# A change to a kernel

A Trainium2 kernel in raw Bass. Each change is traced through the code before it is run; then its result is given, and at the end why.

## The inputs

From the reference program:

~~~python
kernel_name = 'mk_vit_tower_d2_tok_img512_r4_bbe458'
~~~

The reference program's inputs, by name, type and shape:

~~~text
x: float32 [128, 3, 224, 224]
L0_tok_W: float32 [128, 2352]
L0_tok_b: float32 [128]
L0_tok_class_token: float32 [1, 128]
L0_tok_pos_embed: float32 [65, 128]
L0_attn_Wqkv: float32 [128, 1536]
L0_attn_bqkv: float32 [1536]
L0_attn_Wout: float32 [512, 128]
L0_attn_bout: float32 [128]
L0_attn_alphas_raw: float32 [3, 8]
L0_ffn_router_w: float32 [64, 128]
L0_ffn_w1: float32 [512, 128]
L0_ffn_b1: float32 [512]
L0_ffn_w2: float32 [128, 512]
L0_ffn_b2: float32 [128]
L1_attn_W_qkv: float32 [128, 2048]
L1_attn_W_out: float32 [1024, 128]
L1_attn_b_out: float32 [128]
L1_ffn_gate_w: float32 [128, 8]
L1_ffn_gate_b: float32 [8]
L1_ffn_w1: float32 [8, 128, 256]
L1_ffn_b1: float32 [8, 256]
L1_ffn_w2: float32 [8, 256, 128]
L1_ffn_b2: float32 [8, 128]
~~~

## The kernel

This version passes the check below. Parts that the changes do not touch are left out, as marked.

~~~python
import concourse.bass as bass
from concourse import mybir
from contextlib import ExitStack
FP32 = mybir.dt.float32
U32 = mybir.dt.uint32
BF16 = mybir.dt.bfloat16
ALU = mybir.AluOpType
ACT = mybir.ActivationFunctionType
AX = mybir.AxisListType
P = 128
D = 128
GRID = 8
PATCHES = GRID * GRID
SEQ = PATCHES + 1
# ... lines 15 to 18 left out
H, DH = 8, 64
INNER = H * DH
CH = INNER // P
SCALE = DH ** -0.5
ORDER = 3
# ... lines 24 to 27 left out
BANK = 512
# ... lines 29 to 31 left out
        self.index, self.slot = index, slot
def pipelined(eng, items, unroll, depth, lag, step):
    groups, lead = items // unroll, -(-(depth + lag) // unroll)
    assert lead < groups
    def group(g, fixed):
        for j in range(unroll):
            def at(s, j=j):
                slot = (j - s) % unroll
                if fixed:
                    i = g * unroll + j - s
                    return At(i, slot) if 0 <= i < items else None
                return At(g * unroll + (j - s), slot)
            step(j, at)
    for g in range(lead):
        group(g, True)
    with eng.Fori(lead, groups) as g:
        group(g, False)
    for g in range(groups, -(-(items + depth) // unroll)):
        group(g, True)
def stage_scope(nc):
    ctx = ExitStack()
    def sb(name, shape, dt=FP32):
        return ctx.enter_context(nc.sbuf_tensor(name, shape, dt))
    def sem(name):
        return ctx.enter_context(nc.semaphore(name))
    return ctx, sb, sem
def load_constants(nc, pairs):
    ctx, sb, sem = stage_scope(nc)
    with ctx:
        loaded = sem("constants_loaded")
        block = ctx.enter_context(nc.Block())
        @block.sync
        def _(sp):
            for dst, src in pairs:
                sp.dma_start(dst, src).then_inc(loaded, 16)
            sp.wait_ge(loaded, 16 * len(pairs))
def patch_embed(nc, images, x_main, x_tail, h, ps, w_tok, b_tok, pos, cls):
# ... lines 69 to 72 left out
    ctx, sb, sem = stage_scope(nc)
    with ctx:
        xb = sb("x_chunk", [P, 2, KT + 1, n])
        x_in = [[sem(f"x_in_{s}_{i}") for i in range(pieces)] for s in range(2)]
# ... lines 77 to 79 left out
        block = ctx.enter_context(nc.Block())
        @block.sync
        def _(sp):
            def step(j, at):
                a = at(0)
                if a:
                    if not (isinstance(a.index, int) and a.index < 2):
                        sp.wait_ge(tok_ps, a.index - 1)
                    for i in range(pieces):
                        sp.dma_start(xb[:, a.slot, i * kp:(i + 1) * kp, :],
                                     x_main[bass.ds(a.index, 1), :, i * kp:(i + 1) * kp, :]
                                     .rearrange("o p k n -> (o p) k n")).then_inc(x_in[a.slot][i], 16)
                    sp.dma_start(xb[0:KR, a.slot, KT, :],
                                 x_tail[bass.ds(a.index, 1), :, :]
                                 .rearrange("o p n -> (o p) n")).then_inc(x_in[a.slot][pieces - 1], 16)
            pipelined(sp, chunks, 2, 0, 2, step)
        @block.tensor
        def _(pe):
# ... lines 98 to 116 left out
        def _(dve):
            hv = h[:, :].rearrange("p (b t) -> p b t", t=SEQ)
            nc.vector.tensor_scalar(hv[:, :, 0], pos[:, 0:1].to_broadcast([P, images]), cls[:, 0:1],
                                    None, ALU.mult).then_inc(cls_done, 1)
            def step(j, at):
                a = at(0)
                if a:
                    dve.wait_ge(tok_ps, a.index + 1)
                    out = h[:, bass.ds(a.index * (CHUNK_IMAGES * SEQ), CHUNK_IMAGES * SEQ)]\
                        .rearrange("p (b t) -> p b t", t=SEQ)[:, :, 1:SEQ]
                    nc.vector.scalar_tensor_tensor(
                        out=out, in0=ps[:, a.slot, :].rearrange("p (b t) -> p b t", t=PATCHES),
                        scalar=b_tok[:, 0:1],
                        in1=pos[:, 1:SEQ].unsqueeze(1).to_broadcast([P, CHUNK_IMAGES, PATCHES]),
                        op0=ALU.add, op1=ALU.mult).then_inc(tok_done, 1)
            pipelined(dve, chunks, 2, 0, 2, step)
def layer_norm(nc, tag, tokens, h, xn, ps, mean_w):
# ... lines 134 to 142 stand in the diff
        mean_ps = sem(f"mean_ps_{tag}")
# ... lines 144 to 225 stand in the diff
        inv = sb(f"inv_sum_{tag}", [SEQ, 4, H])
# ... lines 227 to 255 stand in the diff
        r_sb = [s(f"r{n}_sb") for n in range(order)]
# ... lines 257 to 278 stand in the diff
                    since(pool, v_ps, a.index, 4, 1)
                    if not masked:
                        since(pool, w_ps, a.index, 4, 1)
                    nc.gpsimd.tensor_copy(xs[:, a.slot:a.slot + 2, :].rearrange("p a t -> p (a t)"),
# ... lines 283 to 302 stand in the diff
                    nc.gpsimd.tensor_tensor(cv[:, 1, a.slot % 2], tv[:, 1, a.slot % 2],
                                            va[:, 0, a.slot], ALU.add).then_inc(c_done[1], 1)
                a = at(2)
                if a:
                    pool.wait_ge(v_sb, a.index + 1)
# ... lines 308 to 320 stand in the diff
                    since(act, s_ps, a.index, 4, 1)
                for n, c in enumerate((m, CH + m)):
                    last = nc.scalar.activation(
                        qk[:, a.slot // 2, c, :], ps[:, 4 + m % 2, n * PAIR:(n + 1) * PAIR],
                        ACT.Identity, bias=b_qk[:, c:c + 1] if b_qk is not None else 0.0)
                last.then_inc(qk_sb, 1)
            def step(j, at):
                a = at(0)
                if a and j % 2 == 0:
# ... lines 330 to 361 stand in the diff
                    since(act, o_ps, a.index - a.slot % 2, 4, 1)
                    nc.scalar.activation(
# ... lines 364 to 375 stand in the diff
                    since(dve, c_done[n], a.index, 2)
                    dst = tv[:, n, a.slot % 2]
                else:
                    since(dve, x_ps, a.index, 2)
                    dst = res[:, a.slot % 2].rearrange("p (h d) -> p h d", d=DH)
                if n == 0:
                    src = ps[0:SEQ, 6:8, 0:CH * (DH + 1)]\
                        .rearrange("p b (c d) -> p b c d", d=DH + 1)[:, :, :, 0:DH]
                    last = nc.vector.tensor_tensor(natural(dst), src, natural(over_d(factor)), ALU.mult)
                else:
                    src = ps[0:SEQ, 5 + n, :].rearrange("p (h d) -> p h d", d=DH)
# ... lines 387 to 399 stand in the diff
                        inv[:, a.slot, :].rearrange("p (c b) -> p b c", b=2),
                        ps[0:SEQ, 6:8, 0:CH * (DH + 1)]
                        .rearrange("p b (c d) -> p b c d", d=DH + 1)[:, :, :, DH]).then_inc(inv_done, 1)
# ... lines 403 to 459 stand in the diff
        @block.tensor
        def _(pe):
            def project_qk(a, m, at):
                pe.wait_ge(xs_copied, a.index + 2)
                if m < 2:
                    if m == 0:
                        if at(OS):
                            pe.wait_ge(o_added, at(OS).index + 2)
                        elif at(3):
                            pe.wait_ge(v_sb, at(3).index + 1)
                    elif at(XS + 1):
                        pe.wait_ge(x_sb, at(XS + 1).index + 1)
                else:
                    pe.wait_ge(qk_sb, 2 * a.index + m - 1)
                for n, c in enumerate((m, CH + m)):
                    last = nc.tensor.matmul(ps[:, 4 + m % 2, n * PAIR:(n + 1) * PAIR],
# ... lines 476 to 478 left out
                last.then_inc(qk_ps, 1)
            def product(n, a):
                for hd in range(H):
# ... lines 482 to 488 left out
                    last = nc.tensor.matmul(out, et[:, a.slot, b, c, :], rhs, start=True, stop=True)
                last.then_inc(r_ps[n], 1)
            def step(j, at):
                even = j % 2 == 0
                a = at(OS)
                if a and even:
                    pe.wait_ge(x_sb, a.index + 2)
                    if at(3):
                        pe.wait_ge(v_sb, at(3).index + 1)
                    elif not (isinstance(a.index, int) and a.index < 2):
# ... lines 499 to 520 stand in the diff
                    project_qk(a, 0, at)
                    project_qk(a, 1, at)
# ... lines 523 to 532 stand in the diff
                        cols = slice((a.slot % 2) * SEQ, (a.slot % 2 + 1) * SEQ)
                        last = nc.tensor.matmul(ps[0:SEQ, b, c * SEQ:(c + 1) * SEQ],
                                                qk[rows, a.slot // 2, c, cols],
                                                qk[rows, a.slot // 2, CH + c, cols],
                                                start=True, stop=True)
                    last.then_inc(s_ps, 1)
                a = at(0)
# ... lines 540 to 556 stand in the diff
                        elif at(OS):
                            pe.wait_ge(o_added, at(OS).index + 2)
                    else:
                        since(pe, v_sb, a.index, 1)
                    nc.tensor.matmul(ps[0:SEQ, 4, :], xs[:, a.slot, :], w_qkv[:, 2 * INNER:3 * INNER],
# ... lines 562 to 583 stand in the diff
                if a:
                    pe.wait_ge(r_sb[-1], a.index + 1)
                    if even and at(0):
                        pe.wait_ge(qk_sb, 2 * at(0).index + 4)
                    else:
                        since(pe, x_sb, a.index, 1)
                    for c in range(CH):
                        last = nc.tensor.transpose(ps[:, 5, c * SEQ:(c + 1) * SEQ],
                                                   res[:, a.slot % 2, c * P:(c + 1) * P],
                                                   ident[0:SEQ, 0:SEQ])
                    last.then_inc(x_ps, 1)
            pipelined(pe, images, 4, OS, 4, step)
def route_with_capacity(nc, tokens, xn, ps, router, expert_ids, before, all_ones, ident, gate_all):
    n = P if tokens % P == 0 else 104
    SL = 2
    ctx, sb, sem = stage_scope(nc)
    with ctx:
# ... lines 601 to 608 left out
        inv = sb("inv_sum_r", [P, SL, 1])
        first = sb("first_choice", [P, SL, E0])
        both = sb("both_choices", [P, SL, E0], BF16)
# ... lines 612 to 625 left out
        block = ctx.enter_context(nc.Block())
        D_ = 2
        def since(eng, sm, index, lag):
            if not (isinstance(index, int) and index < lag):
                eng.wait_ge(sm, index - lag + 1)
# ... lines 631 to 635 left out
        def _(pool):
            def step(j, at):
                a = at(0)
                if a:
                    since(pool, l_ps, a.index, SL)
                    nc.gpsimd.tensor_copy(xs[:, a.slot, :], xn[:, bass.ds(a.index * n, n)])\
                        .then_inc(copied, 1)
            pipelined(pool, tokens // n, SL, D_, SL, step)
        @block.tensor
        def _(pe):
# ... lines 646 to 669 left out
        def _(act):
            def step(j, at):
# ... lines 672 to 681 left out
                if a:
                    act.wait_ge(bc_ps, a.index + 1)
                    nc.scalar.activation(gate_all[:, bass.ds(a.index * n, n)], ps[:, 4 + a.slot, 0:n],
                                         ACT.Copy).then_inc(bc_done, 1)
            pipelined(act, tokens // n, SL, D_, SL, step)
        @block.vector
        def _(dve):
            nc.vector.memset(carry[:, :], 0.0).then_inc(carry_set, 1)
            def step(j, at):
                a = at(0)
                if a:
# ... lines 693 to 695 left out
                    nc.vector.max(top[0:n, sl, :], logits(sl)).then_inc(top_done, 1)
# ... lines 697 to 703 left out
                    nc.vector.tensor_copy(idf[0:n, sl, :], idx[0:n, sl, 0:2]).then_inc(idf_done, 1)
# ... lines 705 to 709 left out
                    nc.vector.scalar_tensor_tensor(out=both[0:n, sl, :], in0=expert_ids[0:n, :],
                                                   scalar=idf[0:n, sl, 1:2], in1=first[0:n, sl, :],
                                                   op0=ALU.is_equal, op1=ALU.add).then_inc(both_done, 1)
                a = at(1)
                if a:
# ... lines 715 to 723 left out
                    nc.vector.scalar_tensor_tensor(out=kept[0:n, sl, :], in0=count[0:n, sl, :],
                                                   scalar=float(CAPACITY), in1=both[0:n, sl, :],
                                                   op0=ALU.is_lt, op1=ALU.mult).then_inc(kept_done, 1)
# ... lines 727 to 743 left out
    ctx, sb, sem = stage_scope(nc)
# ... lines 745 to 749 left out
        block = ctx.enter_context(nc.Block())
        def since(eng, sm, index, lag):
            if not (isinstance(index, int) and index < lag):
                eng.wait_ge(sm, index - lag + 1)
# ... lines 754 to 774 left out
        def _(act):
            def step(j, at):
                a = at(0)
                if a:
                    since(act, y_ps, a.index, 2)
                    for c in range(C):
                        act.wait_ge(up_ps, C * a.index + c + 1)
                        nc.scalar.activation(g1[:, a.slot, c, :], ps[:, c, 0:n], ACT.Gelu,
                                             bias=b1[:, c:c + 1]).then_inc(g_done, 1)
            pipelined(act, tokens // n, 2, 1, 2, step)
        @block.vector
        def _(dve):
            def step(j, at):
                a = at(1)
                if a:
                    cols = bass.ds(a.index * n, n)
                    dve.wait_ge(y_ps, a.index + 1)
                    nc.vector.scalar_tensor_tensor(out=y[:, a.slot, :], in0=ps[:, 4 + a.slot, 0:n],
                                                   scalar=b2[:, 0:1], in1=gate_all[:, cols],
                                                   op0=ALU.add, op1=ALU.mult).then_inc(y_done, 1)
                    dve.wait_ge(y_done, a.index + 1)
                    nc.vector.tensor_tensor(h[:, cols], h[:, cols], y[:, a.slot, :], ALU.add)\
                        .then_inc(h_done, 1)
            pipelined(dve, tokens // n, 2, 1, 2, step)
def dense_mixture(nc, tokens, h, xn, ps, ident, gate_w, gate_b, expert_ids, w1, b1, w2, b2, out):
# ... lines 800 to 803 left out
    ctx, sb, sem = stage_scope(nc)
    with ctx:
# ... lines 806 to 830 left out
        block = ctx.enter_context(nc.Block())
# ... lines 832 to 834 left out
        def since(eng, sm, index, lag, per=1):
            if not (isinstance(index, int) and index < lag):
                eng.wait_ge(sm, index * per - (lag - 1) * per)
# ... lines 838 to 842 left out
        def _(sp):
            def step(j, at):
                a = at(2)
                if a:
                    sp.wait_ge(acc_done, E1 * a.index + E1)
                    sp.dma_start(out[bass.ds(a.index * n, n), :], acc[0:n, a.slot, :])\
                        .then_inc(stored[a.slot], 16)
            pipelined(sp, tokens // n, SL, D_, SL, step)
            for i in range(SL):
                sp.wait_ge(stored[i], 16 * len(range(i, tokens // n, SL)))
        @block.gpsimd
        def _(pool):
            def step(j, at):
                a = at(0)
                if a:
                    since(pool, l_ps, a.index, SL)
                    since(pool, base_ps, a.index, SL)
                    cols = bass.ds(a.index * n, n)
                    nc.gpsimd.tensor_copy(xs[:, a.slot, :], xn[:, cols])
                    nc.gpsimd.tensor_copy(hs[:, a.slot, :], h[:, cols]).then_inc(copied, 1)
            pipelined(pool, tokens // n, SL, D_, SL, step)
        @block.tensor
        def _(pe):
            def up(a, b):
# ... lines 867 to 874 left out
                last.then_inc(hid_ps, 1)
            def down(a, b):
# ... lines 877 to 885 left out
                last.then_inc(y_ps, 1)
# ... lines 887 to 917 left out
        def _(act):
            def relu(a, b):
# ... lines 920 to 922 left out
                for i in range(HB):
                    c = b * HB + i
                    last = nc.scalar.activation(hid[:, a.slot, c, :], ps[:, b % 2, i * P:i * P + n],
                                                ACT.Relu, bias=b1[:, c:c + 1])
                last.then_inc(hid_sb, 1)
# ... lines 928 to 952 left out
        def _(dve):
            def step(j, at):
                a = at(0)
                if a:
                    i, sl = a.index, a.slot
# ... lines 958 to 969 left out
                    nc.vector.tensor_tensor(gap[0:n, sl, :], top[0:n, sl, 1:2], top[0:n, sl, 0:1],
                                            ALU.subtract).then_inc(gap_done, 1)
# ... lines 972 to 984 left out
                    nc.vector.tensor_tensor(wt[0:n, sl, :], wt[0:n, sl, :], first[0:n, sl, :],
                                            ALU.add).then_inc(wt_done, 1)
                    assert done[0] == STEPS
                a = at(1)
                if a:
                    i, sl = a.index, a.slot
                    dve.wait_ge(wt_done, i + 1)
                    dve.wait_ge(base_sb, i + 1)
                    for e in range(E1):
                        if e % 4 == 0:
                            dve.wait_ge(y_ps, 2 * i + e // 4 + 1)
                        if e:
                            dve.wait_ge(acc_done, E1 * i + e)
                        nc.vector.scalar_tensor_tensor(
                            out=acc[0:n, sl, :], in0=ps[0:n, 2 + e // 4, (e % 4) * D:(e % 4 + 1) * D],
# ... lines 1000 to 1021 stand in the diff
    with ctx:
        ps = ctx.enter_context(nc.psum_tensor("ps", [P, 8, BANK], FP32))
        S = {}
        pairs = []
        for name, (ap, shape) in A.items():
            if name in ("x_main", "x_tail"):
                continue
            S[name] = ctx.enter_context(nc.sbuf_tensor(f"s_{name}", shape,
                                                       BF16 if name in ("before", "all_ones") else FP32))
            pairs.append((S[name][tuple(slice(None) for _ in shape)], ap))
        h = ctx.enter_context(nc.sbuf_tensor("h", [P, tokens], FP32))
        xn = ctx.enter_context(nc.sbuf_tensor("xn", [P, tokens], FP32))
# ... lines 1034 to 1046 stand in the diff
                                S["all_ones"], S["ident"], gate_all)
            shared_mlp(nc, tokens, h, xn, ps, S["f0_w1"], S["f0_b1"], S["f0_w2"], S["f0_b2"], gate_all)
        layer_norm(nc, "a1", tokens, h, xn, ps, mean_w)
        attention(nc, "a1", images, h, xn, ps, S["ident"], S["a1_wqkv"], S["a1_wout"], S["a1_bout"],
                  1, w_dist=w_dist, dist=S["dist"])
# ... lines 1052 to 1066 stand in the diff
           L1_ffn_gate_b, L1_ffn_w1, L1_ffn_b1, L1_ffn_w2, L1_ffn_b2):
    import math
    import numpy as np
    import ml_dtypes
    import concourse.bacc as bacc
    from concourse.bass_utils import run_bass_kernel_spmd
    a = np.asarray
    images = x.shape[0]
# ... lines 1075 to 1086 left out
    def repeated(v, rows):
        return np.broadcast_to(a(v)[None], (rows,) + a(v).shape)
# ... lines 1089 to 1091 left out
    dist = np.exp(-np.abs(place[None, :] - place[:, None]) / np.float32(math.e))
    dist = (dist / dist.sum(-1)).T
    rank = np.arange(P)
    data = {
        "x_main": rows[:, :KT * P].reshape(chunks, KT, P, n).transpose(0, 2, 1, 3),
        "x_tail": rows[:, KT * P:],
        "w_tok": w_tok,
        "b_tok": a(L0_tok_b)[:, None],
        "pos": a(L0_tok_pos_embed).T,
# ... lines 1101 to 1107 stand in the diff
        "f0_router": a(L0_ffn_router_w).T,
        "f0_w1": a(L0_ffn_w1).T,
        "f0_b1": a(L0_ffn_b1).reshape(F0 // P, P).T,
        "f0_w2": chunk_rows(a(L0_ffn_w2).T),
        "f0_b2": a(L0_ffn_b2)[:, None],
# ... lines 1113 to 1125 left out
        "expert_ids": np.tile(np.arange(E0, dtype=np.float32), (P, 1)),
# ... lines 1127 to 1140 left out
~~~

## The check

Each version is built for the chip and then run in the instruction-level simulator with its race detector on. The run must end, and the outputs must be finite and agree with the reference within bounds. A version can fail by a data race, a semaphore race, a deadlock, NaN or inf, wrong values, a read of memory that it has not written, or a refusal by the build. The simulator fills memory that was never written with NaN and refuses most reads of bytes that still belong to an earlier tile.

## Change 1, to the kernel above

~~~diff
--- before.py
+++ after.py
@@ -134,9 +134,9 @@
     n = 416 if tokens % 832 == 0 else 260
     ctx, sb, sem = stage_scope(nc)
     with ctx:
-        xc = sb(f"centered_{tag}", [P, 2, n])
+        xc = sb(f"centered_{tag}", [P, 4, n])
         sq = sb(f"squared_{tag}", [P, 2, n])
-        sd = sb(f"deviation_{tag}", [P, 2, n])
+        lv = sb(f"log_var_{tag}", [P, 2, n])
         rstd = sb(f"rstd_{tag}", [P, 2, n])
         eps = sb(f"eps_{tag}", [P, 1])
         eps_set = sem(f"eps_set_{tag}")
@@ -144,82 +144,82 @@
         centered = sem(f"centered_{tag}_s")
         squared = sem(f"squared_{tag}_s")
         var_ps = sem(f"var_ps_{tag}")
-        sd_done = sem(f"sd_done_{tag}")
+        log_done = sem(f"log_done_{tag}")
         rstd_done = sem(f"rstd_done_{tag}")
         normed = sem(f"normed_{tag}")
         block = ctx.enter_context(nc.Block())
         def cols(t, i):
             return t[:, bass.ds(i * n, n)]
-        def started(i, lag):
-            return not (isinstance(i, int) and i < lag)
+        def since(eng, sm, index, lag):
+            if not (isinstance(index, int) and index < lag):
+                eng.wait_ge(sm, index - lag + 1)
         @block.tensor
         def _(pe):
             def step(j, at):
                 a = at(0)
                 if a:
-                    if started(a.index, 2):
-                        pe.wait_ge(centered, a.index - 1)
+                    since(pe, centered, a.index, 4)
                     nc.tensor.matmul(ps[:, a.slot, 0:n], mean_w[:, :], cols(h, a.index),
                                      start=True, stop=True).then_inc(mean_ps, 1)
-                a = at(1)
+                a = at(2)
                 if a:
                     pe.wait_ge(squared, a.index + 1)
-                    nc.tensor.matmul(ps[:, 2 + a.slot, 0:n], mean_w[:, :], sq[:, a.slot, :],
+                    since(pe, log_done, a.index, 4)
+                    nc.tensor.matmul(ps[:, 4 + a.slot, 0:n], mean_w[:, :], sq[:, a.slot % 2, :],
                                      start=True, stop=True).then_inc(var_ps, 1)
-            pipelined(pe, tokens // n, 2, 2, 2, step)
+            pipelined(pe, tokens // n, 4, 3, 4, step)
         @block.scalar
         def _(act):
             act.wait_ge(eps_set, 1)
             def step(j, at):
+                a = at(1)
+                if a:
+                    act.wait_ge(centered, a.index + 1)
+                    since(act, var_ps, a.index, 2)
+                    nc.scalar.activation(sq[:, a.slot % 2, :], xc[:, a.slot, :], ACT.Square)\
+                        .then_inc(squared, 1)
                 a = at(2)
                 if a:
                     act.wait_ge(var_ps, a.index + 1)
-                    if started(a.index, 2):
-                        act.wait_ge(rstd_done, a.index - 1)
-                    nc.scalar.activation(sd[:, a.slot, :], ps[:, 2 + a.slot, 0:n], ACT.Sqrt,
-                                         bias=eps[:, 0:1]).then_inc(sd_done, 1)
-                a = at(0)
-                if a:
-                    act.wait_ge(centered, a.index + 1)
-                    if started(a.index, 2):
-                        act.wait_ge(var_ps, a.index - 1)
-                        act.wait_ge(sd_done, a.index - 1)
-                    nc.scalar.activation(sq[:, a.slot, :], xc[:, a.slot, :], ACT.Square)\
-                        .then_inc(squared, 1)
-            pipelined(act, tokens // n, 2, 2, 2, step)
+                    nc.scalar.activation(lv[:, a.slot % 2, :], ps[:, 4 + a.slot, 0:n], ACT.Ln,
+                                         bias=eps[:, 0:1]).then_inc(log_done, 1)
+                    act.wait_ge(log_done, a.index + 1)
+                    since(act, normed, a.index, 2)
+                    nc.scalar.activation(rstd[:, a.slot % 2, :], lv[:, a.slot % 2, :], ACT.Exp,
+                                         scale=-0.5).then_inc(rstd_done, 1)
+            pipelined(act, tokens // n, 4, 3, 4, step)
         @block.vector
         def _(dve):
             nc.vector.memset(eps[:, :], EPS).then_inc(eps_set, 1)
             def step(j, at):
-                a = at(2)
-                if a:
-                    dve.wait_ge(sd_done, a.index + 1)
-                    if started(a.index, 2):
-                        dve.wait_ge(normed, a.index - 1)
-                    nc.vector.reciprocal(rstd[:, a.slot, :], sd[:, a.slot, :]).then_inc(rstd_done, 1)
-                    dve.wait_ge(rstd_done, a.index + 1)
-                    nc.vector.tensor_tensor(cols(xn, a.index), xc[:, a.slot, :], rstd[:, a.slot, :],
-                                            ALU.mult).then_inc(normed, 1)
                 a = at(0)
                 if a:
                     dve.wait_ge(mean_ps, a.index + 1)
-                    if started(a.index, 2):
-                        dve.wait_ge(normed, a.index - 1)
+                    since(dve, normed, a.index, 4)
                     nc.vector.tensor_tensor(xc[:, a.slot, :], cols(h, a.index), ps[:, a.slot, 0:n],
                                             ALU.subtract).then_inc(centered, 1)
-            pipelined(dve, tokens // n, 2, 2, 2, step)
-def attention(nc, tag, images, h, xn, ps, ident, w_qkv, w_out, b_out, order, b_qk=None, b_v=None,
-              alphas_raw=None, w_dist=None, dist=None):
+                a = at(3)
+                if a:
+                    dve.wait_ge(rstd_done, a.index + 1)
+                    nc.vector.tensor_tensor(cols(xn, a.index), xc[:, a.slot, :], rstd[:, a.slot % 2, :],
+                                            ALU.mult).then_inc(normed, 1)
+            pipelined(dve, tokens // n, 4, 3, 4, step)
+def attention(nc, tag, images, h, xn, ps, ident, w_qkv, w_out, b_out, order, b_qk=None,
+              alphas=None, w_dist=None, dist=None):
     masked = order > 1
-    XS = 3 + order
-    OS = XS + 2
+    TS = 3
+    RS = 4
+    XS = RS + order
+    OS = XS + 2 + XS % 2
     PAIR = 2 * SEQ
+    DROP = 1e30
     ctx, sb, sem = stage_scope(nc)
     with ctx:
         xs = sb(f"xn_images_{tag}", [P, 4, SEQ])
         qk = sb(f"qk_{tag}", [P, 2, 2 * CH, PAIR])
         v = sb(f"v_{tag}", [SEQ, 4, H, DH + 1])
-        shifted = sb(f"shifted_{tag}", [SEQ, 2, 2, CH, SEQ])
+        neg_s = sb(f"neg_scores_{tag}", [SEQ, 2, 2, CH, SEQ])
+        below = sb(f"below_max_{tag}", [SEQ, 2, 2, CH, SEQ])
         e = sb(f"e_{tag}", [SEQ, 2, 2, CH, SEQ])
         neg_max = sb(f"neg_max_{tag}", [SEQ, 2, 2, CH])
         et = sb(f"eT_{tag}", [SEQ, 4, 2, CH, SEQ])
@@ -227,29 +227,26 @@
         res = sb(f"res_{tag}", [SEQ, 2, INNER])
         res_t = sb(f"resT_{tag}", [P, 2, CH, PAIR])
         if masked:
-            neg_s = sb(f"neg_scores_{tag}", [SEQ, 2, 2, CH, SEQ])
             low8 = sb(f"low8_{tag}", [SEQ, 2, 2, CH, 8])
-            least = sb(f"least_kept_{tag}", [SEQ, 2, 2, CH])
-            keep = sb(f"keep_{tag}", [SEQ, 2, 2, CH, SEQ])
-            em = sb(f"e_masked_{tag}", [SEQ, 2, 2, CH, SEQ])
-            al = sb(f"alphas_{tag}", [SEQ, ORDER, H])
+            drop = sb(f"drop_{tag}", [SEQ, 2, 2, CH, SEQ])
+            far = sb(f"below_masked_{tag}", [SEQ, 2, 2, CH, SEQ])
             inv_a = sb(f"inv_sum_alpha_{tag}", [SEQ, 2, H])
             va = sb(f"v_alpha_{tag}", [SEQ, 2, 4, H, DH])
             tv = sb(f"Av_{tag}", [SEQ, 2, 2, H, DH])
             cv = sb(f"horner_{tag}", [SEQ, 2, 2, H, DH])
         else:
-            em = e
+            far = below
             wv = sb(f"dist_values_{tag}", [SEQ, 4, D])
         def s(name):
             return sem(f"{name}_{tag}")
-        ones_set, alphas_set = s("ones_set"), s("alphas_set")
+        ones_set = s("ones_set")
         xs_copied = s("xs_copied")
         qk_ps, qk_sb = s("qk_ps"), s("qk_sb")
         v_ps, v_sb, va_done = s("v_ps"), s("v_sb"), s("va_done")
         s_ps, neg_done, low_done = s("s_ps"), s("neg_done"), s("low_done")
-        max_done, least_done, keep_done = s("max_done"), s("least_done"), s("keep_done")
-        shift_done, exp_done = s("shift_done"), s("exp_done")
-        em_done = s("em_done") if masked else exp_done
+        max_done, drop_done, below_done = s("max_done"), s("drop_done"), s("below_done")
+        far_done = s("far_done") if masked else below_done
+        exp_done = s("exp_done")
         t_ps, et_sb = s("t_ps"), s("et_sb")
         inv_done, inv_a_done = s("inv_done"), s("inv_a_done")
         r_ps = [s(f"r{n}_ps") for n in range(order)]
@@ -257,22 +254,21 @@
         c_done = [s(f"c{n}_done") for n in range(2)]
         x_ps, x_sb = s("x_ps"), s("x_sb")
         w_ps, w_sb = s("w_ps"), s("w_sb")
+        d_ps, d_added = s("d_ps"), s("d_added")
         o_ps, o_added = s("o_ps"), s("o_added")
         block = ctx.enter_context(nc.Block())
         def since(eng, sm, index, lag, more=0):
             if not (isinstance(index, int) and index < lag):
                 eng.wait_ge(sm, index - lag + 1 + more)
-        def scores(i=None):
-            return ps[0:SEQ, 0:2, 0:CH * SEQ].rearrange("p b (c k) -> p b c k", k=SEQ)
         def natural(t):
             return t.rearrange("p (c b) d -> p b c d", b=2)
         def over_d(t):
             return t.unsqueeze(2).to_broadcast([SEQ, H, DH])
+        def over_keys(t):
+            return t.unsqueeze(3).to_broadcast([SEQ, 2, CH, SEQ])
         @block.gpsimd
         def _(pool):
             nc.gpsimd.memset(v[:, :, :, DH:DH + 1], 1.0).then_inc(ones_set, 1)
-            if masked:
-                pool.wait_ge(alphas_set, 1)
             def step(j, at):
                 a = at(0)
                 if a and j % 2 == 0:
@@ -283,20 +279,13 @@
                                           xn[:, bass.ds(a.index * SEQ, PAIR)]).then_inc(xs_copied, 2)
                 if not masked:
                     return
-                a = at(3)
+                a = at(RS)
                 if a:
                     pool.wait_ge(r_sb[0], a.index + 1)
                     since(pool, r_ps[1], a.index, 2)
                     nc.gpsimd.tensor_tensor(cv[:, 0, a.slot % 2], tv[:, 0, a.slot % 2],
                                             va[:, 1, a.slot], ALU.add).then_inc(c_done[0], 1)
-                a = at(1)
-                if a:
-                    pool.wait_ge(exp_done, a.index + 1)
-                    pool.wait_ge(keep_done, a.index + 1)
-                    since(pool, t_ps, a.index, 2)
-                    nc.gpsimd.tensor_tensor(em[:, a.slot % 2], e[:, a.slot % 2], keep[:, a.slot % 2],
-                                            ALU.mult).then_inc(em_done, 1)
-                a = at(4)
+                a = at(RS + 1)
                 if a:
                     pool.wait_ge(r_sb[1], a.index + 1)
                     since(pool, r_ps[2], a.index, 2)
@@ -308,13 +297,12 @@
                     since(pool, c_done[1], a.index, 4)
                     for n in range(2):
                         nc.gpsimd.tensor_tensor(va[:, n, a.slot], v[:, a.slot, :, 0:DH],
-                                                over_d(al[:, n, :]), ALU.mult).then_inc(va_done, 1)
+                                                over_d(alphas[:, n, :]), ALU.mult).then_inc(va_done, 1)
                     pool.wait_ge(va_done, 2 * a.index + 2)
             pipelined(pool, images, 4, OS, 4, step)
         @block.scalar
         def _(act):
-            if masked:
-                nc.scalar.activation(al[:, :, :], alphas_raw, ACT.Gelu).then_inc(alphas_set, 1)
+            act.wait_ge(ones_set, 1)
             def qk_out(a, m):
                 act.wait_ge(qk_ps, 2 * a.index + m + 1)
                 if m == 0:
@@ -330,32 +318,38 @@
                     qk_out(a, 0)
                     qk_out(a, 1)
                 a = at(1)
-                if a and masked:
+                if a:
                     act.wait_ge(s_ps, a.index + 1)
-                    nc.scalar.activation(neg_s[:, a.slot % 2], scores(), ACT.Copy, scale=-1.0)\
-                        .then_inc(neg_done, 1)
+                    since(act, far_done, a.index, 2)
+                    nc.scalar.activation(neg_s[:, a.slot % 2],
+                                         ps[0:SEQ, 0:2, 0:CH * SEQ]
+                                         .rearrange("p b (c k) -> p b c k", k=SEQ),
+                                         ACT.Copy, scale=-1.0).then_inc(neg_done, 1)
                 a = at(0)
                 if a and j % 2 == 0:
                     qk_out(a, 2)
                     qk_out(a, 3)
                 a = at(2)
+                if a:
+                    act.wait_ge(v_ps, a.index + 1)
+                    since(act, r_ps[0], a.index, 4)
+                    if masked:
+                        since(act, va_done, a.index, 4, a.index - 3)
+                    nc.scalar.activation(v[:, a.slot, :, 0:DH],
+                                         ps[0:SEQ, 4, :].rearrange("p (h d) -> p h d", d=DH),
+                                         ACT.Copy).then_inc(v_sb, 1)
+                    if not masked:
+                        act.wait_ge(w_ps, a.index + 1)
+                        since(act, d_ps, a.index - a.slot % 2, 4, 1)
+                        nc.scalar.activation(wv[:, a.slot], ps[0:SEQ, 3, BANK - D:BANK], ACT.Copy)\
+                            .then_inc(w_sb, 1)
+                a = at(TS)
                 if a:
                     act.wait_ge(t_ps, a.index + 1)
                     since(act, r_ps[-1], a.index, 4)
                     nc.scalar.activation(
                         et[:, a.slot], ps[0:SEQ, 2:4, 0:CH * SEQ].rearrange("p b (c k) -> p b c k", k=SEQ),
                         ACT.Copy).then_inc(et_sb, 1)
-                    if not masked:
-                        act.wait_ge(w_ps, a.index + 1)
-                        since(act, o_ps, a.index - a.slot % 2, 4, 1)
-                        nc.scalar.activation(wv[:, a.slot], ps[0:SEQ, 3, BANK - D:BANK], ACT.Copy)\
-                            .then_inc(w_sb, 1)
-                a = at(1)
-                if a:
-                    act.wait_ge(shift_done, a.index + 1)
-                    since(act, em_done if masked else t_ps, a.index, 2)
-                    nc.scalar.activation(e[:, a.slot % 2], shifted[:, a.slot % 2], ACT.Exp, scale=SCALE)\
-                        .then_inc(exp_done, 1)
                 a = at(XS)
                 if a:
                     act.wait_ge(x_ps, a.index + 1)
@@ -364,12 +358,15 @@
                         res_t[:, a.slot // 2, :, (a.slot % 2) * SEQ:(a.slot % 2 + 1) * SEQ],
                         ps[:, 5, 0:CH * SEQ].rearrange("p (c q) -> p c q", q=SEQ), ACT.Copy)\
                         .then_inc(x_sb, 1)
+                a = at(2)
+                if a:
+                    act.wait_ge(far_done, a.index + 1)
+                    since(act, t_ps, a.index, 2)
+                    nc.scalar.activation(e[:, a.slot % 2], far[:, a.slot % 2], ACT.Exp, scale=-SCALE)\
+                        .then_inc(exp_done, 1)
             pipelined(act, images, 4, OS, 4, step)
         @block.vector
         def _(dve):
-            dve.wait_ge(ones_set, 1)
-            if masked:
-                dve.wait_ge(alphas_set, 1)
             def read_out(n, a, factor):
                 dve.wait_ge(r_ps[n], a.index + 1)
                 if n < order - 1:
@@ -387,13 +384,14 @@
                     last = nc.vector.tensor_tensor(dst, src, over_d(factor), ALU.mult)
                 last.then_inc(r_sb[n], 1)
             def step(j, at):
+                even = j % 2 == 0
                 a = at(OS)
-                if a and j % 2 == 0:
+                if a and even:
                     dve.wait_ge(o_ps, a.index + 2)
                     hp = h[:, bass.ds(a.index * SEQ, PAIR)]
                     nc.vector.scalar_tensor_tensor(out=hp, in0=ps[:, 4, 0:PAIR], scalar=b_out[:, 0:1],
                                                    in1=hp, op0=ALU.add, op1=ALU.add).then_inc(o_added, 2)
-                a = at(3)
+                a = at(RS)
                 if a:
                     dve.wait_ge(r_ps[0], a.index + 1)
                     nc.vector.reciprocal(
@@ -403,57 +401,45 @@
                     dve.wait_ge(inv_done, a.index + 1)
                     if masked:
                         nc.vector.tensor_tensor(inv_a[:, a.slot % 2, :], inv[:, a.slot, :],
-                                                al[:, ORDER - 1, :], ALU.mult).then_inc(inv_a_done, 1)
+                                                alphas[:, ORDER - 1, :], ALU.mult).then_inc(inv_a_done, 1)
                         dve.wait_ge(inv_a_done, a.index + 1)
                         read_out(0, a, inv_a[:, a.slot % 2, :])
                     else:
                         read_out(0, a, inv[:, a.slot, :])
-                a = at(1)
-                if a:
-                    dve.wait_ge(s_ps, a.index + 1)
-                    if masked:
-                        dve.wait_ge(neg_done, a.index + 1)
-                    nc.vector.tensor_reduce(neg_max[:, a.slot % 2], scores(), AX.X, ALU.max,
-                                            negate=True).then_inc(max_done, 1)
-                    dve.wait_ge(max_done, a.index + 1)
-                    since(dve, exp_done, a.index, 2)
-                    nc.vector.tensor_tensor(
-                        shifted[:, a.slot % 2], scores(),
-                        neg_max[:, a.slot % 2].unsqueeze(3).to_broadcast([SEQ, 2, CH, SEQ]),
-                        ALU.add).then_inc(shift_done, 1)
+                if a and even and not masked:
+                    dve.wait_ge(d_ps, a.index + 2)
+                    hp = h[:, bass.ds(a.index * SEQ, PAIR)]
+                    nc.vector.tensor_tensor(hp, hp, ps[:, 6, BANK - PAIR:BANK], ALU.add)\
+                        .then_inc(d_added, 2)
+                a = at(2)
+                if a:
+                    sl = a.slot % 2
+                    dve.wait_ge(neg_done, a.index + 1)
+                    nc.vector.tensor_reduce(neg_max[:, sl], neg_s[:, sl], AX.X, ALU.min)\
+                        .then_inc(max_done, 1)
                     if masked:
                         for b in range(2):
                             for c in range(CH):
-                                last = nc.vector.max(low8[:, a.slot % 2, b, c, :],
-                                                     neg_s[:, a.slot % 2, b, c, :])
+                                last = nc.vector.max(low8[:, sl, b, c, :], neg_s[:, sl, b, c, :])
                         last.then_inc(low_done, 1)
+                b = at(RS + 1)
+                if b and masked:
+                    read_out(1, b, inv[:, b.slot, :])
+                if a:
+                    dve.wait_ge(max_done, a.index + 1)
+                    since(dve, exp_done, a.index, 2)
+                    nc.vector.tensor_tensor(below[:, sl], neg_s[:, sl], over_keys(neg_max[:, sl]),
+                                            ALU.subtract).then_inc(below_done, 1)
+                    if masked:
                         dve.wait_ge(low_done, a.index + 1)
-                        nc.vector.tensor_scalar(least[:, a.slot % 2], low8[:, a.slot % 2, :, :, 1],
-                                                -1.0, None, ALU.mult).then_inc(least_done, 1)
-                        dve.wait_ge(least_done, a.index + 1)
-                        since(dve, em_done, a.index, 2)
-                        nc.vector.tensor_tensor(
-                            keep[:, a.slot % 2], scores(),
-                            least[:, a.slot % 2].unsqueeze(3).to_broadcast([SEQ, 2, CH, SEQ]),
-                            ALU.is_ge).then_inc(keep_done, 1)
-                a = at(4)
-                if a and masked:
-                    read_out(1, a, inv[:, a.slot, :])
-                a = at(2)
-                if a:
-                    dve.wait_ge(v_ps, a.index + 1)
-                    since(dve, r_ps[0], a.index, 4)
-                    if masked:
-                        since(dve, va_done, a.index, 4, a.index - 3)
-                    dst = v[:, a.slot, :, 0:DH]
-                    src = ps[0:SEQ, 4, :].rearrange("p (h d) -> p h d", d=DH)
-                    if b_v is not None:
-                        last = nc.vector.tensor_tensor(
-                            dst, src, b_v.rearrange("p (h d) -> p h d", d=DH), ALU.add)
-                    else:
-                        last = nc.vector.tensor_copy(dst, src)
-                    last.then_inc(v_sb, 1)
-                a = at(5)
+                        nc.vector.tensor_tensor(drop[:, sl], neg_s[:, sl],
+                                                over_keys(low8[:, sl, :, :, 1]),
+                                                ALU.is_gt).then_inc(drop_done, 1)
+                        dve.wait_ge(drop_done, a.index + 1)
+                        nc.vector.scalar_tensor_tensor(out=far[:, sl], in0=drop[:, sl], scalar=DROP,
+                                                       in1=below[:, sl], op0=ALU.mult, op1=ALU.add)\
+                            .then_inc(far_done, 1)
+                a = at(RS + 2)
                 if a and masked:
                     read_out(2, a, inv[:, a.slot, :])
             pipelined(dve, images, 4, OS, 4, step)
@@ -499,22 +485,26 @@
                         pe.wait_ge(o_added, a.index)
                     for c in range(CH):
                         last = nc.tensor.matmul(ps[:, 4, 0:PAIR], w_out[:, c, :], res_t[:, a.slot // 2, c, :],
-                                                start=(c == 0), stop=(masked and c == CH - 1))
-                    if not masked:
-                        pe.wait_ge(w_sb, a.index + 2)
-                        for n in range(2):
-                            last = nc.tensor.matmul(ps[:, 4, n * SEQ:(n + 1) * SEQ], wv[:, a.slot + n, :],
-                                                    dist[0:SEQ, :], start=False, stop=(n == 1))
+                                                start=(c == 0), stop=(c == CH - 1))
                     last.then_inc(o_ps, 2)
-                a = at(3)
+                a = at(RS)
                 if a:
                     pe.wait_ge(et_sb, a.index + 1)
                     pe.wait_ge(v_sb, a.index + 1)
+                    since(pe, r_sb[0], a.index, 1)
                     if masked:
                         since(pe, r_sb[1], a.index, 2)
                         since(pe, r_sb[2], a.index, 3)
                     else:
-                        since(pe, r_sb[0], a.index, 1)
+                        since(pe, d_added, a.index - a.slot % 2, 2 - a.slot % 2,
+                              1 - a.slot % 2)
+                    if even and not masked:
+                        pe.wait_ge(w_sb, a.index + 2)
+                        for n in range(2):
+                            last = nc.tensor.matmul(ps[:, 6, BANK - PAIR + n * SEQ:BANK - PAIR + (n + 1) * SEQ],
+                                                    wv[:, a.slot + n, :], dist[0:SEQ, :],
+                                                    start=True, stop=True)
+                        last.then_inc(d_ps, 2)
                     product(0, a)
                 a = at(0)
                 if a and even:
@@ -523,10 +513,7 @@
                 a = at(1)
                 if a:
                     pe.wait_ge(qk_sb, 2 * (a.index - a.slot % 2) + 4)
-                    since(pe, shift_done, a.index, 1)
-                    if masked:
-                        since(pe, keep_done, a.index, 1)
-                        since(pe, neg_done, a.index, 1)
+                    since(pe, neg_done, a.index, 1)
                     for hd in range(H):
                         c, b = hd // 2, hd % 2
                         rows = slice(b * DH, (b + 1) * DH)
@@ -540,17 +527,16 @@
                 if a and even:
                     project_qk(a, 2, at)
                     project_qk(a, 3, at)
-                a = at(4)
+                a = at(RS + 1)
                 if a and masked:
                     pe.wait_ge(c_done[0], a.index + 1)
-                    if at(3):
-                        pe.wait_ge(r_sb[0], at(3).index + 1)
+                    if at(RS):
+                        pe.wait_ge(r_sb[0], at(RS).index + 1)
                     else:
                         since(pe, r_sb[1], a.index, 1)
                     product(1, a)
                 a = at(2)
                 if a:
-                    pe.wait_ge(xs_copied, a.index - a.slot % 2 + 2)
                     if even:
                         if at(0):
                             pe.wait_ge(qk_sb, 2 * at(0).index + 3)
@@ -562,22 +548,24 @@
                                      start=True, stop=True).then_inc(v_ps, 1)
                     if not masked:
                         since(pe, w_sb, a.index, 1)
-                        since(pe, et_sb, a.index, 1)
+                        since(pe, et_sb, a.index, 2)
                         nc.tensor.matmul(ps[0:SEQ, 3, BANK - D:BANK], xs[:, a.slot, :], w_dist[:, :],
                                          start=True, stop=True).then_inc(w_ps, 1)
-                a = at(2)
-                if a:
-                    pe.wait_ge(em_done, a.index + 1)
+                a = at(TS)
+                if a:
+                    pe.wait_ge(exp_done, a.index + 1)
                     since(pe, et_sb, a.index, 1)
+                    if not masked and at(2):
+                        pe.wait_ge(w_sb, at(2).index + 1)
                     for b in range(2):
                         for c in range(CH):
                             last = nc.tensor.transpose(ps[0:SEQ, 2 + b, c * SEQ:(c + 1) * SEQ],
-                                                       em[:, a.slot % 2, b, c, :], ident[0:SEQ, 0:SEQ])
+                                                       e[:, a.slot % 2, b, c, :], ident[0:SEQ, 0:SEQ])
                     last.then_inc(t_ps, 1)
-                a = at(5)
+                a = at(RS + 2)
                 if a and masked:
                     pe.wait_ge(c_done[1], a.index + 1)
-                    if not at(3):
+                    if not at(RS):
                         since(pe, r_sb[2], a.index, 1)
                     product(2, a)
                 a = at(XS)
@@ -1000,22 +988,42 @@
                             scalar=wt[0:n, sl, e:e + 1], in1=acc[0:n, sl, :],
                             op0=ALU.mult, op1=ALU.add).then_inc(acc_done, 1)
             pipelined(dve, tokens // n, SL, D_, SL, step)
-def fold_distance_weights(nc, ps, wt_t, w_out2, w_dist):
+def fold_weights(nc, ps, mean_w, alphas_raw, alphas, bv_col, alpha_col_raw, w_out, b_out, b_out_all,
+                 wt_t, w_out2, w_dist):
     ctx, sb, sem = stage_scope(nc)
     with ctx:
+        acol = sb("alpha_col", [P, CH, ORDER])
+        asum = sb("alpha_sum", [P, CH])
+        abv = sb("alpha_bv", [P, CH])
+        gelu_done, asum_done, abv_done = sem("alphas_gelu"), sem("alpha_summed"), sem("alpha_bv_done")
         folded_ps, folded = sem("folded_ps"), sem("folded")
         block = ctx.enter_context(nc.Block())
+        @block.scalar
+        def _(act):
+            nc.scalar.activation(acol[:, :, :], alpha_col_raw, ACT.Gelu).then_inc(gelu_done, 1)
+            nc.scalar.activation(alphas[:, :, :], alphas_raw, ACT.Gelu).then_inc(gelu_done, 1)
+            act.wait_ge(gelu_done, 2)
         @block.tensor
         def _(pe):
             for c in range(CH):
                 last = nc.tensor.matmul(ps[:, 0, 0:D], wt_t[:, c, :], w_out2[:, c, :],
                                         start=(c == 0), stop=(c == CH - 1))
+            pe.wait_ge(abv_done, 1)
+            for c in range(CH):
+                last = nc.tensor.matmul(ps[:, 1, 0:1], w_out[:, c, :], abv[:, c:c + 1],
+                                        start=(c == 0), stop=(c == CH - 1))
             last.then_inc(folded_ps, 1)
         @block.vector
         def _(dve):
+            nc.vector.memset(mean_w[:, :], 1.0 / D).then_inc(folded, 1)
+            dve.wait_ge(gelu_done, 2)
+            nc.vector.tensor_reduce(asum[:, :], acol[:, :, :], AX.X, ALU.add).then_inc(asum_done, 1)
+            dve.wait_ge(asum_done, 1)
+            nc.vector.tensor_tensor(abv[:, :], asum[:, :], bv_col, ALU.mult).then_inc(abv_done, 1)
             dve.wait_ge(folded_ps, 1)
             nc.vector.tensor_copy(w_dist[:, :], ps[:, 0, 0:D]).then_inc(folded, 1)
-            dve.wait_ge(folded, 1)
+            nc.vector.tensor_tensor(b_out_all[:, :], ps[:, 1, 0:1], b_out, ALU.add).then_inc(folded, 1)
+            dve.wait_ge(folded, 3)
 def vit_tower(nc, A, images, out):
     tokens = images * SEQ
     ctx = ExitStack()
@@ -1034,13 +1042,16 @@
         mean_w = ctx.enter_context(nc.sbuf_tensor("mean_w", [P, P], FP32))
         w_dist = ctx.enter_context(nc.sbuf_tensor("w_dist", [P, D], FP32))
         load_constants(nc, pairs)
-        set_mean_weights(nc, mean_w)
-        fold_distance_weights(nc, ps, S["a1_wt_t"], S["a1_wout2"], w_dist)
+        alphas = ctx.enter_context(nc.sbuf_tensor("alphas", [SEQ, ORDER, H], FP32))
+        b_out0 = ctx.enter_context(nc.sbuf_tensor("b_out0", [P, 1], FP32))
+        fold_weights(nc, ps, mean_w, S["a0_alphas"][:, :, :], alphas, S["a0_bv"][:, :],
+                     S["a0_alpha_col"][:, :, :], S["a0_wout"], S["a0_bout"][:, :], b_out0,
+                     S["a1_wt_t"], S["a1_wout2"], w_dist)
         patch_embed(nc, images, A["x_main"][0], A["x_tail"][0], h, ps, S["w_tok"], S["b_tok"],
                     S["pos"], S["cls"])
         layer_norm(nc, "a0", tokens, h, xn, ps, mean_w)
-        attention(nc, "a0", images, h, xn, ps, S["ident"], S["a0_wqkv"], S["a0_wout"], S["a0_bout"],
-                  ORDER, b_qk=S["a0_bqk"], b_v=S["a0_bv"][:, :], alphas_raw=S["a0_alphas"][:, :, :])
+        attention(nc, "a0", images, h, xn, ps, S["ident"], S["a0_wqkv"], S["a0_wout"], b_out0,
+                  ORDER, b_qk=S["a0_bqk"], alphas=alphas)
         layer_norm(nc, "f0", tokens, h, xn, ps, mean_w)
         with nc.sbuf_tensor("gate_all", [P, tokens], FP32) as gate_all:
             route_with_capacity(nc, tokens, xn, ps, S["f0_router"], S["expert_ids"], S["before"],
@@ -1052,15 +1063,6 @@
         layer_norm(nc, "f1", tokens, h, xn, ps, mean_w)
         dense_mixture(nc, tokens, h, xn, ps, S["ident"], S["f1_gate"], S["f1_gate_b"], S["expert_ids"],
                       S["f1_w1"], S["f1_b1"], S["f1_w2"], S["f1_b2"], out)
-def set_mean_weights(nc, mean_w):
-    ctx, sb, sem = stage_scope(nc)
-    with ctx:
-        mean_w_set = sem("mean_w_set")
-        block = ctx.enter_context(nc.Block())
-        @block.vector
-        def _(dve):
-            nc.vector.memset(mean_w[:, :], 1.0 / D).then_inc(mean_w_set, 1)
-            dve.wait_ge(mean_w_set, 1)
 def kernel(x, L0_tok_W, L0_tok_b, L0_tok_class_token, L0_tok_pos_embed, L0_attn_Wqkv, L0_attn_bqkv,
            L0_attn_Wout, L0_attn_bout, L0_attn_alphas_raw, L0_ffn_router_w, L0_ffn_w1, L0_ffn_b1,
            L0_ffn_w2, L0_ffn_b2, L1_attn_W_qkv, L1_attn_W_out, L1_attn_b_out, L1_ffn_gate_w,
@@ -1101,7 +1103,9 @@
         "cls": a(L0_tok_class_token).T,
         "a0_wqkv": a(L0_attn_Wqkv),
         "a0_bqk": a(L0_attn_bqkv)[:2 * INNER].reshape(2 * CH, P).T,
-        "a0_bv": repeated(a(L0_attn_bqkv)[2 * INNER:], SEQ),
+        "a0_bv": a(L0_attn_bqkv)[2 * INNER:].reshape(CH, P).T,
+        "a0_alpha_col": np.repeat(a(L0_attn_alphas_raw).T, DH, axis=0).reshape(CH, P, ORDER)
+        .transpose(1, 0, 2),
         "a0_wout": chunk_rows(a(L0_attn_Wout)),
         "a0_bout": a(L0_attn_bout)[:, None],
         "a0_alphas": repeated(L0_attn_alphas_raw, SEQ),
~~~

### Trace

1. The hunks in order.
- layer_norm: `xc` grows to 4 slots. `sd` becomes `lv`, and Sqrt plus reciprocal becomes Ln plus Exp. Unroll is 4, depth 3. Mean uses banks 0-3, variance banks 4-7.
- attention setup: `TS=3`, `RS=4`, `XS=RS+order`, `OS=XS+2+XS%2`; new `below`, `drop`, `far`, `d_ps`, `d_added`; `keep`, `em`, `shifted` and `least` go.
- Pool: shifts moved from 3 and 4 to `RS` and `RS + 1`, `em` block removed, `alphas` passed in.
- ACT: `neg_s` in both layers, `v` copy moved here, Exp reads `far`.
- DVE: `d_added` addition from bank 6, reduce by min, drop mask.
- PE: the distance product moves from bank 4 to bank 6 columns 382..511; waits altered.
- fold_weights: alphas, bias folding, `mean_w`, banks 0 and 1.
- Host: `a0_bv` by column, new `a0_alpha_col`.

2. layer_norm slots. Is an `xc` slot rewritten early? Item i+4 waits `normed >= i+1`, and `normed` of i follows `rstd_done`, `var_ps` and `squared` of i. `sq` has `since(act, var_ps, a.index, 2)`. `rstd` has `since(act, normed, a.index, 2)`. `lv` of i+2 is written on ACT after Exp of i, and ACT is strict FIFO by the Trainium skill's TensorE page, with `act.wait_ge(log_done, ...)` for i+1 between them. Bank 4+slot is held by `since(pe, log_done, a.index, 4)`. These close.

3. layer_norm progress. At step 7, PE does mean 7 (centered >= 4) and variance 5 (squared >= 6, from ACT step 6). ACT does square 6, Ln 5 and Exp 5 (normed >= 4, from DVE step 6). DVE does centre 7 and multiply 4. There is no cycle. The assert needs `lead = ceil(7/4) = 2 < groups`, so at least 12 items. The input list gives `x` 128 images, which give 20 items and 5 groups, while 64 would give 10 items and 2 groups. So the assert holds.

4. fold_weights. PE waits `abv_done` before the bank 1 matmuls, and `folded_ps` rises on the last one. DVE then copies banks 0 and 1. `folded` receives 1+1+1 and the wait is 3. `gelu_done` reaches 2, matching both waits. Is the bias algebra right? The rows of A are normalised by the ones column, so order 3 adds (a0+a1+a2)·bv, which is `asum * bv`. `np.repeat(...).reshape(CH, P, ORDER).transpose(1, 0, 2)` matches `reshape(CH, P).T`. Closed.

5. Mask values. `nc.vector.max` gives `low8[..., 1]`, the second largest of `neg_s`. `is_gt` drops only the largest, as the former keep did. `far = 1e30 + below` gives exp(-1.25e29) = 0, and kept entries have `below >= 0`. `far` reads `drop` after `drop_done`; `below` was issued before `drop` on the same strict-FIFO queue, so `drop`'s completion covers it. `neg_s` reuse waits `far_done` at lag 2. Values close.

6. Masked layer: RS=4, XS=7, OS=10. Step 20: product(0,16) waits `r_sb[0]>=16`, `r_sb[1]>=15`, `r_sb[2]>=14`. The last earlier products are 15, 14 and 13, so banks 6 and 7 are free. product(1,15) waits `r_sb[0]>=17`; product(2,14) writes bank 7 and follows that wait. `va_done` in the v copy is 2i-6, exactly both halves of item i-4. Closed.

7. Cycle check, step 20. DVE `far` 18 needs `neg_done` 19 (ACT step 19) and product(1,15), which needs r0 of 16 from this same DVE step, issued earlier. ACT issues its v copy, eT copy and x copy before Exp 18, and none needs `far_done` 18. PE transposes 17, whose Exp ran in ACT step 19. The Pool's c0 and c1 precede its wait on `v_sb` 18. No deadlock is found.

8. xs wait removed at `at(2)`. The pair's projection already waited `xs_copied >= a.index + 2` two or three steps earlier on PE. Closed.

9. Bank 3 in the unmasked layer: w columns 384..511 against transposes in 0..259. The w matmul of k-2 waits `since(pe, et_sb, a.index, 2)`, covering transpose k-4, the last one. The transpose waits `w_sb` of `at(2)`. Bank-level separation holds.

10. Bank 6 in the unmasked layer (RS=4, XS=5, OS=8). The even step writes distance products to bank 6 and then issues `product(0, a)`. DVE runs `read_out(0, ...)`, which increments `r_sb[0]`, and only afterwards `nc.vector.tensor_tensor(hp, hp, ps[:, 6, BANK - PAIR:BANK], ALU.add)`, incrementing `d_added` by 2. Does the next, odd product wait for that read?
 The wait is `since(pe, d_added, a.index - a.slot % 2, 2 - a.slot % 2, 1 - a.slot % 2)`.
 - i=0: index 0, lag 2, skipped.
 - i=1: index 0, lag 1, skipped.
 - i=2: 2-2+1+1 = 2, so pair 0 is done.
 - i=3: 2-1+1+0 = 2, again only pair 0. Pair 2's read finishes at 4.
 - i=16: 16. i=17: 16-1+1+0 = 16; the addition for pair 16 brings 18.
 The odd product therefore does not wait for its own pair's addition.

11. Does another wait order it? Product 17 waits `r_sb[0] >= 17`, the increment before the addition. `et_sb >= 18` comes from ACT step 20; ACT's latest needs there are `far_done` 17 (DVE step 19) for neg 19 and `t_ps` 17. `v_sb` 17 is older. Within PE step 20 after product 16: `o_added` is for DVE's first operation of the step, `neg_done` 18 and `exp_done` 17 rest on DVE step 19 at the latest, and `x_sb`, `qk_sb` and `w_sb` rest on ACT and PE. Exp 18, which does need DVE work after the addition, is awaited by PE only at transposes 18, after product 17. Nothing closes the gap.

12. Do the accesses meet? `src = ps[0:SEQ, 6:8, 0:CH * (DH + 1)]` shows product 0's results in banks 6 and 7, columns 0..259, partitions 0..64. The addition reads bank 6, columns 382..511, all 128 partitions. Bytes are disjoint, but bank and quadrants are shared. The Trainium skill's PSUM page says a TensorE write and a VectorE read on one bank × quadrant collide even at disjoint columns. The first pair is product 1 against the addition for images 0 and 1.

13. Remaining place: the `wv` rewrite waits `d_ps` of the pair four back (i=16: 14, pair 12), issued at step 16 and needed at step 18. Closed.

14. Ranking: the unordered PE write and DVE read on bank 6 in layer a1 recurs for every odd image. Whether they overlap in time depends on the schedule, yet no semaphore orders them. The layer_norm assert holds, since 128 images give 5 groups. The forecast is a PSUM bank conflict reported as a data race.

Verdict before the run: it fails with a data race (chance of passing: 22 in 100).

### Result

The version failed with a data race.

~~~text
PsumBankConflict: PSUM bank conflict (core 0): PE WRITE(ps) and the earlier DVE READ(ps) both use PSUM bank 6, partitions 0-31, and nothing orders them: the earlier instruction is DVE instruction #3343 and engine PE is only synchronized with DVE instructions through #3342.
Prior Instruction I-5593 : DVE TensorTensor out=[dt.float32@h_set:[[8320, 128], [1, 130]]] in=[dt.float32@h_set:[[8320, 128], [1, 130]], dt.float32@ps_set+3454:[[4096, 128], [1, 130]]] op=AluOpType.add  update:S[d_added_a1]+=2
Current Instruction I-5967 :  PE Matmult wait:S[r0_sb_a1]>=1 out=[dt.float32@ps_set+3072:[[4096, 65], [1, 65]]] in=[dt.float32@v_a1_set+520:[[2080, 65], [1, 65]], dt.float32@eT_a1_set+520:[[2080, 65], [1, 65]]] start_tensor_calc=True stop_tensor_calc=True tile_size=(128, 128) tile_position=(0, 0) 
~~~

## Trying a fix

Steps 10 to 12 found it: product 1 (I-5967) waits `r0_sb_a1` >= 1, but not the `d_added_a1` += 2 of I-5593, DVE #3343, on bank 6. The repair must make odd product i wait for i + 1, and leave even i at i.

~~~diff
--- before.py
+++ after.py
@@ -497,6 +497,5 @@
                         since(pe, r_sb[2], a.index, 3)
                     else:
-                        since(pe, d_added, a.index - a.slot % 2, 2 - a.slot % 2,
-                              1 - a.slot % 2)
+                        since(pe, d_added, a.index - a.slot % 2, 2 - 2 * (a.slot % 2), 1)
                     if even and not masked:
                         pe.wait_ge(w_sb, a.index + 2)
~~~

Odd i now has base i - 1, lag 0 and extra 1, so it waits for i + 1, also at i = 1, where 0 < 0 does not skip. Even i still waits for i. The addition needs only `d_ps` and `r_ps[0]` of the preceding PE step, so no cycle arises, and it orders the last pair's addition before its output addition too. Layer a0 does not use the line. A later fault in a1 or the last stages could still be hidden. Chance of passing: 88 in 100.

The patched version passed the check.

The pass confirms that ordering the odd product behind its pair's addition ends the race; the patched version was not run on a chip. The patch cures it and gives up the unsafe overlap. The even wait for i now repeats what odd product i - 1 already required. The forecast's "needs only `d_ps` and `r_ps[0]`" is false: DVE first passes `o_ps` and `x_ps` waits too, though PE has issued that work earlier.

## Why change 1 failed

The deciding rule is the Trainium skill's PSUM page: TensorE and VectorE may not use one bank × quadrant at once, even at disjoint columns. Before the change the distance product was accumulated in bank 4, and DVE's one read of it lay between `o_ps` and `o_added`; in layer a1 all of DVE's reads of bank 6 for an image were over by its `r_sb[0]` increment. A chip would be exposed to `PSUM_COLLISION` and wrong data whenever the two overlap. That was not run.

The trace in hindsight. The forecast of the trace was right, and steps 10, 11 and 12 decide it and hold; step 12 named the very pair reported. The message bears out steps 3 and 14: the `h` row of 8320 elements means 128 images, so n = 416, 20 items and 5 groups, and `lead = 2` satisfies the assert. The pass shows that no second fault was hidden from the check in the rest of the patched version.

To carry over. When a new PSUM result is parked in spare columns of a bank that another engine drains separately, compute the wait value before every later TensorE write to that bank and quadrant for the first even and odd item, and check that it, or another wait that orders the write, covers the last read, not only an earlier increment on the reading engine.
